# A change to a kernel

A Trainium2 kernel in raw Bass. Each change is traced through the code before it is run; then its result is given, and at the end why.

## The inputs

From the reference program:

~~~python
kernel_name = 'mk_gnn_preln_d4_gnn_r16_3ef119'
~~~

The reference program's inputs, by name, type and shape:

~~~text
x: float32 [6250, 128]
src: int32 [100000]
dst: int32 [100000]
edge_attr_32: float32 [100000, 32]
edge_attr_32_n2: float32 [100000, 32]
edge_attr_64: float32 [100000, 64]
edge_attr_64_n2: float32 [100000, 64]
edge_type_16: int32 [100000]
edge_weight: float32 [100000]
L0_gnn_eps: float32 [1]
L1_gnn_W_node: float32 [128, 128]
L1_gnn_b_node: float32 [128]
L1_gnn_conv_weight: float32 [3, 128, 128]
L1_gnn_w_ih: float32 [384, 128]
L1_gnn_w_hh: float32 [384, 128]
L1_gnn_b_ih: float32 [384]
L1_gnn_b_hh: float32 [384]
L2_gnn_weight: float32 [8, 128, 128]
L2_gnn_comp: float32 [16, 8]
L2_gnn_attn_w1: float32 [320, 128]
L2_gnn_attn_b1: float32 [128]
L2_gnn_attn_w2: float32 [128, 1]
L2_gnn_attn_b2: float32 [1]
L2_gnn_update: float32 [128, 128]
L3_gnn_W: float32 [128, 128]
L3_gnn_b: float32 [128]
~~~

## The kernel

This version passes the check below. Parts that the changes do not touch are left out, as marked.

~~~python
from contextlib import ExitStack, nullcontext
import concourse.bass as bass
from concourse import mybir
ALU = mybir.AluOpType
ACT = mybir.ActivationFunctionType
AX = mybir.AxisListType
F32 = mybir.dt.float32
BF16 = mybir.dt.bfloat16
I32 = mybir.dt.int32
U32 = mybir.dt.uint32
P = 128
D = 128
N = 6250
E = 100000
GN = 4
NG = -(-N // (P * GN))
NT = NG * GN
NP = NT * P
BLK = -(-N // P)
PAD_NODE = BLK * P - 1
R, B = 16, 8
LAYERS = 3
# ... lines 23 to 25 left out
BANK = 512
LN_EPS = 1e-5
TB = 112
NB = 7
ET = TB * NB
EP = ET * P
FULL = E // P
REST = E - FULL * P
# ... lines 34 to 43 stand in the diff
EW_N = E // EW_P
# ... lines 45 to 51 stand in the diff
C_MAX = (TB * P + (CH - 1) * BLK) // CH
T3_TB, T3_NB = 99, 8
T3 = T3_TB * T3_NB
S3 = T3 + BLK - 1
FULL3 = S3 // RD
ASIDE = T3 * KC
B4 = 4
HALF = NRD // 2
CHUNKS = NB * KC
PASS_L0, PASS_L1, PASS_L2, PASS_L3 = 0, 1, 1 + LAYERS, 2 + LAYERS
PASS_PLACE = PASS_L1
# ... lines 63 to 69 stand in the diff
def tile_at(step):
# ... lines 71 to 77 stand in the diff
        def sb(name, shape, dt=F32):
            return ctx.enter_context(nc.sbuf_tensor(name, shape, dt))
        def sem(name):
            return ctx.enter_context(nc.semaphore(name))
        def dram(name, shape, dt=F32):
            return nc.dram_tensor(name, shape, dt, kind="Internal").ap()
# ... lines 84 to 97 stand in the diff
        ident = sb("ident", [P, P])
        before = sb("before", [P, P])
        before_b = sb("before_b", [P, P], BF16)
# ... lines 101 to 107 stand in the diff
        tcol3 = sb("tcol3", [T3_TB, T3_NB])
        thr3 = sb("thr3", [T3_TB, T3_NB])
        X = sb("X", [P, NT, D])
        HNA = sb("HNA", [P, NT, W1])
        HN = HNA[:, :, 0:D]
        HTA = sb("HTA", [P, NT * W1])
        HT = HTA[:, 0:NP]
        acc3 = HTA[:, :].rearrange("p (t c) -> p t c", c=W1)
        HG = sb("HG", [P, GN, D])
        HS = sb("HS", [P, GN, D])
        gate = sb("gate", [P, T3_NB * SW // 2])
# ... lines 119 to 124 left out
        nbias = sb("nbias", [P, NT])
# ... lines 126 to 151 stand in the diff
        rows0 = 4 * EW_C * DE + EW_N
        rows = HTA[0:TB, rows0:rows0 + 2 * NB * P].rearrange("p (k b c) -> p k b c", k=2, b=NB)
# ... lines 154 to 182 stand in the diff
        pre_w = gate[0:BLK, 3 * BANK:3 * BANK + NB * P].rearrange("s (b c) -> s b c", b=NB)
        hi_f = gate[:, 0:ET]
# ... lines 185 to 190 left out
        rel3 = hs_t
        ix_d = ix_src
        b3_i = w_l[:, :].bitcast(I32)
        key3 = sb("key3", [T3_TB, T3_NB])
# ... lines 195 to 206 left out
        L3_rows = big[:, 0:SC * P].rearrange("p (c x) -> p c x", c=SC)
        bounds_w = big[0:BLK, SC * P:(SC + 2) * P].rearrange("s (k c) -> s k c", k=2)
        bb3 = gate[:, 0:S3]
        of_b3 = gate[0:BLK, S3:2 * S3]
        own3 = gate[:, S3:2 * S3]
        end3 = gate[:, 2 * S3:3 * S3]
# ... lines 213 to 218 stand in the diff
        b_hh = sb("b_hh", [P, 3])
# ... lines 220 to 232 left out
        ab2 = sb("ab2", [R, 1])
# ... lines 234 to 240 stand in the diff
        s_iota = sem("s_iota")
# ... lines 242 to 247 left out
        s_tabc = sem("s_tabc")
        s_x = [sem(f"s_x{k}") for k in range(XC)]
        s_w = sem("s_w")
        s_rdy = sem("s_rdy")
        s_tr = sem("s_tr")
# ... lines 253 to 258 stand in the diff
        s_ews = sem("s_ews")
        s_qst = sem("s_qst")
        s_qld = [sem("s_qld0"), sem("s_qld1")]
        s_qrdy = sem("s_qrdy")
# ... lines 263 to 265 left out
        s_pl = sem("s_pl")
# ... lines 267 to 274 left out
        s_sct = [sem(f"s_sct{q}") for q in range(4)]
# ... lines 276 to 282 left out
        s_g = [sem(f"s_g{u}") for u in range(RD)]
        s_mm = sem("s_mm")
# ... lines 285 to 290 left out
        s_hst = sem("s_hst")
# ... lines 292 to 304 left out
        s_aw = sem("s_aw")
        s_gs = sem("s_gs")
# ... lines 307 to 322 left out
        def stores(phase):
            return b("hst", phase)
# ... lines 325 to 330 left out
        def rounds(eng, r0, r1):
            return nullcontext(r0) if r1 == r0 + 1 else eng.Fori(r0, r1)
        def group(t, g):
# ... lines 334 to 339 stand in the diff
            for c in range(c0, c1):
                t = i * GN + c // 4
                if t < BLK:
# ... lines 343 to 348 stand in the diff
        def _(sp):
            for s in (s_hst, *s_ts):
                sp.sem_inc(s, 16)
            sp.wait_ge(s_pad, 1)
            for k in range(XC - 1):
                at = slice(k * XT, (k + 1) * XT)
# ... lines 355 to 390 left out
                .then_inc(s_zd, 16)
# ... lines 392 to 402 stand in the diff
                at = bass.ds(c * EW_C, EW_C)
                sp.dma_start(za[:, q, 0, :, :], z_dram[:, at, :]).then_inc(s_ewl[q], 16)
                sp.dma_start(za[:, q, 1, :, :], e_dram[:, at, :]).then_inc(s_ewl[q], 16)
# ... lines 406 to 413 left out
            def h_store(phase, src, ready, at):
                with sp.Fori(0, NG) as i:
                    sp.wait_ge(ready, i + at + 1)
# ... lines 417 to 432 stand in the diff
            t_out = t_rows.rearrange("(t p r) d -> p t (r d)", p=P, r=R)
            def table_out(h):
                def step(i):
                    for t in range(i * GN + 2 * h, min(BLK, i * GN + 2 * h + 2)):
                        for e in range(2):
                            sp.wait_ge(s_te[e], 1 + 2 * (t + 1))
                        sp.dma_start(t_out[:, t, :], t_buf[t % 2]).then_inc(s_ts[t % 2], 16)
                return step
            def rows_out(i):
# ... lines 442 to 447 stand in the diff
                sp.wait_ge(s_a6, b("a6", N3) + i + 1)
                sp.dma_start(out_of[:, bass.ds(i * GN, GN), :], HS[:]).then_inc(s_hst, 16)
            sp.wait_ge(s_a6, b("a6", N3) + NG)
# ... lines 451 to 453 left out
        def _(pool):
# ... lines 455 to 470 left out
            nc.gpsimd.iota(thr3[:], [[KC * T3_TB, T3_NB]], base=KC - 1, channel_multiplier=KC,
# ... lines 472 to 482 stand in the diff
                nc.gpsimd.tensor_tensor(rstd[:, at], var_e[:, at], mhalf[:], ALU.pow).then_inc(s_rs, 1)
                pool.wait_ge(s_rs, b("ln", phase) + i + 1)
                nc.gpsimd.tensor_tensor(nbias[:, at], nmean[:, at], rstd[:, at], ALU.mult).then_inc(s_ln, 1)
            placed = [0]
            def scatter(n):
                for c in range(placed[0], min(CHUNKS, placed[0] + n)):
                    v, k = divmod(c, KC)
                    nc.gpsimd.indirect_dma_start(
                        by_src, bass.IndirectOffsetOnAxis(ap=cix[:, c:c + 1], axis=0),
# ... lines 492 to 506 stand in the diff
                deviation(N0, i)
                if i < SC:
                    gather(E_w[:, i, :], ew_flat.rearrange("(t c) -> t c", c=P), tix[:, i:i + 1]).then_inc(s_tg[1], 16)
# ... lines 510 to 516 stand in the diff
                    pool.wait_ge(s_cix, done)
# ... lines 518 to 524 left out
            for c in range(2):
                gather(erps[:, c * D:(c + 1) * D], h_rows, eix_u[:, c:c + 1]).then_inc(s_eg, 16)
# ... lines 527 to 532 stand in the diff
                pool.wait_ge(s_sct[q], 16 * (CHUNKS // 4))
# ... lines 534 to 545 stand in the diff
            def unit():
                units[0] += 1
                pe.wait_ge(s_rdy, units[0])
# ... lines 549 to 567 stand in the diff
            def staircase(k0, k1, tb, nb, steps):
# ... lines 569 to 578 left out
            def by_step(k, of):
                for c in range(SC):
                    last = nc.tensor.transpose(two[:, k, c * P:(c + 1) * P], of(c), ident[:])
                return last
            def by_edge(k, tiles):
                unit()
                for t in range(NB):
                    at = t * TB if t < 4 else BANK + (t - 4) * TB
                    last = nc.tensor.transpose(two[:, k, at:at + TB], tiles[:, t, :], ident[0:TB, 0:TB])
                last.then_inc(s_tr, 1)
            def turn(dst, src, done):
                for j in range(GN):
                    last = nc.tensor.transpose(ps[:, dst, j * P:(j + 1) * P], src(j), ident[:])
                last.then_inc(done, 1)
            def new_h(j):
                return dS[:, j * P:(j + 1) * P]
# ... lines 595 to 607 stand in the diff
                nc.tensor.transpose(ps[:, 5, l * D:(l + 1) * D], ih_raw[:, l, :], ident[:])
                nc.tensor.transpose(ps[:, 6, l * D:(l + 1) * D], hh_raw[:, l, :], ident[:])
            nc.tensor.transpose(ps[:, 7, 0:D], l3_raw, ident[:]).then_inc(s_tr, 1)
# ... lines 611 to 670 left out
            def ordered_half(k, h, i):
                for rr in range(HALF):
                    one_round(k, h * HALF + rr, D, lambda r, u, rr=rr: order(i, rr, u))
            for l in range(LAYERS):
                pe.wait_ge(s_a10, b("a10", G0 + l))
# ... lines 676 to 686 stand in the diff
                added((k + 1) * S)
# ... lines 688 to 743 left out
            for k in range(2):
                mm(two[:, 2 + k, 0:BANK], bounds_w[:, k, :], of_b3[:, 0:BANK])
                last = mm(two[:, 2 + k, BANK:S3], bounds_w[:, k, :], of_b3[:, BANK:S3])
# ... lines 747 to 753 stand in the diff
                pe.wait_ge(s_a7, b("a7", N2) + i)
                for j in range(GN):
                    last = mm(ps[:, 0, j * D:(j + 1) * D], HT[:, bass.ds((i * GN + j) * P, P)], upd[:])
# ... lines 757 to 774 left out
        def _(dve):
# ... lines 776 to 783 left out
                def turn(self, i, steps):
                    self.k, self.at = 0, i * steps
                def leave(self, turns, steps):
                    assert self.k == steps
                    self.base, self.k, self.at = self.base + turns * steps, 0, 0
# ... lines 789 to 793 left out
            def signal(s):
                V.memset(note[:, noted[0]:noted[0] + 1], 0.0).then_inc(s, 1)
                noted[0] += 1
            units = [0]
            def ready(ins):
                ins.then_inc(s_rdy, 1)
            def unit_done():
                units[0] += 1
                dve.wait_ge(s_tr, units[0])
# ... lines 803 to 814 left out
            V.tensor_scalar(ident[:], irow[:], icol[:], None, ALU.is_equal)
# ... lines 816 to 835 stand in the diff
                for j in range(GN):
# ... lines 837 to 849 left out
            for i in range(NG):
                if i * GN % XT == 0:
                    k = min(i * GN // XT, XC - 1)
# ... lines 853 to 867 stand in the diff
            with dve.Fori(0, NG) as i:
                dve.wait_ge(s_hg, b("ln", LN0) + i + 1)
                V.scalar_tensor_tensor(xg3(i), group(HN, i), eps1[:], xg3(i), ALU.mult, ALU.add).then_inc(s_init, 1)
# ... lines 871 to 882 left out
            def one_round(k, r, ahead, acc, n, of, weight, blocks, extra=None, steps=RD):
                _, at_b = nc.values_load_multi_w_load_instructions(
                    blocks[0:1, bass.ds(r * RD, steps)], engines=[mybir.EngineType.DVE],
                    min_val=0, max_val=BLK - 1,
                    skip_runtime_bounds_check_because="a block of the staircase lies in 0 to BLK - 1 by its construction")
                for u in range(steps):
                    s = r * RD + u
                    if u < ahead:
                        build(k, (u + LEAD) % MR, s + LEAD, of, weight)
                    dve.wait_ge(s_mm, k * S + s + 1)
                    dve.wait_ge(s_add, SLOTS + k * S + s)
                    to = acc[:, bass.ds(at_b[u], 1), 0:n].rearrange("p t d -> p (t d)")
                    V.tensor_tensor(to, to, ps[:, u % SLOTS, 0:n], ALU.add).then_inc(s_add, 1)
# ... lines 896 to 905 stand in the diff
                link(V.tensor_reduce(ew_r[:], za[:, q, 0, :, :], AX.X, ALU.add))
                V.tensor_copy(ew_t[:, bass.ds(c * EW_C, EW_C)], ew_r[:]).then_inc(s_ewc, 1)
# ... lines 908 to 918 left out
            gather_pass(PASS_L0, 0, SORT_AT, X, D, rel, w_l, b_i)
# ... lines 920 to 926 stand in the diff
            link(V.tensor_copy(rows[:, 1], rows_i[:, 1]))
# ... lines 928 to 937 stand in the diff
            V.tensor_copy(ihT, ps[:, 5, 0:3 * D])
            V.tensor_copy(hhT[:], ps[:, 6, 0:3 * D])
            ready(V.tensor_copy(w3T[:], ps[:, 7, 0:D]))
# ... lines 941 to 959 left out
            def lanes(t, n, m):
                return t.rearrange("s (b c) -> s b c", c=1).broadcast_to((n, t.shape[1], m))
# ... lines 962 to 973 left out
            V.tensor_copy(pre_w, lanes(c_pre[:], BLK, P))
# ... lines 975 to 986 stand in the diff
            dve.wait_ge(s_tg[1], 16 * SC)
# ... lines 988 to 1005 left out
            def place(r, u):
# ... lines 1007 to 1012 left out
                    return
# ... lines 1014 to 1025 stand in the diff
                    V.tensor_copy(pos[:, bass.ds(j * PB, PB)], pos_f[:]).then_inc(s_pos, 1)
            def places(j, q):
                at = bass.ds(j * B4, B4)
# ... lines 1029 to 1032 left out
                def over(t):
                    return t[:, bass.ds(v, 1), :].broadcast_to((P, KC, HB))
# ... lines 1035 to 1048 left out
            for l in range(LAYERS):
# ... lines 1050 to 1067 left out
                else:
                    def order_and_relation(r, u, k=k):
# ... lines 1070 to 1075 stand in the diff
                ph = G0 + l
                def gru_n(i):
# ... lines 1078 to 1123 left out
            ready(V.tensor_scalar(adiag[:], ident[0:R, 0:R], alog[:, 1:2], None, ALU.mult))
# ... lines 1125 to 1144 stand in the diff
            V.memset(G[:, :, D:W1], 1.0)
            lead_in(PASS_L2, rel, None)
# ... lines 1147 to 1159 stand in the diff
            unit_done()
# ... lines 1161 to 1163 left out
            link(V.tensor_scalar(own3, own3, icol[:], None, ALU.is_le))
# ... lines 1165 to 1184 stand in the diff
                dve.wait_ge(s_a3, b("a3", N2) + i + 1)
                for j in range(GN):
                    at = bass.ds(i * GN + j, 1)
                    ins = V.scalar_tensor_tensor(tS[:, j * D:(j + 1) * D], ps[:, 0, j * D:(j + 1) * D],
# ... lines 1189 to 1197 left out
            lead_in(PASS_L3, rel3, None)
# ... lines 1199 to 1205 stand in the diff
            def n3_y(i):
                dve.wait_ge(s_a1, b("a1", N3) + i)
                for j in range(GN):
                    at = bass.ds(i * GN + j, 1)
                    ins = V.scalar_tensor_tensor(HG[:, j, :], acc3[:, at, 0:D].rearrange("p t d -> p (t d)"),
# ... lines 1211 to 1213 left out
            def n3_out(i):
# ... lines 1215 to 1217 left out
                for j in range(GN):
                    ins = V.tensor_tensor(HS[:, j, :], ps[:, 0, j * D:(j + 1) * D], b3[:], ALU.add)
# ... lines 1220 to 1223 left out
        def _(act):
# ... lines 1225 to 1236 left out
            act.dma_start(key_i[0:FULL - (NB - 1) * TB, NB - 1:NB],
                         lasts[(NB - 1) * TB:FULL, P - 1:P], allow_slow_non_contiguous=True).then_inc(s_key, 16)
            def tile_table(to, name):
# ... lines 1240 to 1253 stand in the diff
                    if free:
# ... lines 1255 to 1303 left out
            for l in range(LAYERS):
# ... lines 1305 to 1342 left out
                else:
                    unrolled([(0, copy_in(ph)), (4, table_odd(0)), (0, gates_rz), (4, table_odd(1)), (0, gate_n),
# ... lines 1345 to 1355 stand in the diff
                A.copy(HTA[:, lo:hi], zf[:, 0:1].broadcast_to((P, hi - lo))).then_inc(s_zero, 1)
# ... lines 1357 to 1378 left out
~~~

## The check

Each version is built for the chip and then run in the instruction-level simulator with its race detector on. The run must end, and the outputs must be finite and agree with the reference within bounds. A version can fail by a data race, a semaphore race, a deadlock, NaN or inf, wrong values, a read of memory that it has not written, or a refusal by the build. The simulator fills memory that was never written with NaN and refuses most reads of bytes that still belong to an earlier tile. The race detector takes semaphore waits and drains, with what follows from them, as order. Queue order serves between TensorE's matmuls and transposes, except in the row-tile case below; on another engine it does not order a compute instruction's write after an earlier compute instruction's read, whatever the distance. It also counts as data races, when nothing orders them, two engines on one PSUM bank and 32-partition quadrant, reads included; two matmuls from different row tiles of one tiling mode into one bank and quadrant; and two Pool instructions in which different Q7 cores both read or both write the same 16 partitions, the cores being counted from each operand's start partition. A wait on an engine's compute instruction covers its earlier compute instructions. Most reads of SBUF or PSUM bytes last written under another tensor's name are refused, padding included.

## Change 1, to the kernel above

~~~diff
--- before.py
+++ after.py
@@ -34,10 +34,14 @@
 S = ET + BLK - 1
 RD = 32
 NRD = S // RD
+RING = 64
+FEED = ET // RD
+ROW_B, ROW_SLOT = 0, 32
+QA = 16
 SC = 7
 SW = SC * P
-LEAD = 8
-MR = 16
+LEAD = 4
+MR = 8
 SLOTS = 4
 W1 = D + 1
 EW_P, EW_C = 125, 16
@@ -45,7 +49,6 @@
 EW_CHUNKS = EW_N // EW_C
 PB = 8
 PLACES = ET // PB
-QB = 16
 CH = 4
 KC = P // CH
 HB = BLK + 1
@@ -63,7 +66,7 @@
 PASS_ORDER = {PASS_L1 + 1: (0, 4), PASS_L1 + 2: (4, NB)}
 SORT_AT = 1
 PLACE_AT = 1
-KEY3_AT, LIST3_AT = 8, 14
+KEY3_AT, LIST3_AT, LAST_AHEAD = 8, 14, 22
 XT, XC = 3 * GN, 4
 LN0, N0, G0, G1, G2, N2, N3 = range(7)
 SCT = {G0: 0, G1: 5, G2: 13}
@@ -71,7 +74,7 @@
     t = step * 2 * TB // (HALF * RD)
     return t if (step + 1) * 2 * TB // (HALF * RD) > t else None
 def gnn_kernel(nc, a, out):
-    assert S == NRD * RD
+    assert S == NRD * RD and BLK + 8 <= RING <= BLK + RD and RING & RING - 1 == 0
     assert NB * C_MAX <= ASIDE and C_MAX <= P * KC and T3 * KC + NB * P * KC < 1 << 17
     assert NRD % 2 == 0 and T3_TB <= P
     with ExitStack() as ctx:
@@ -84,14 +87,13 @@
         h_rows = dram("h_rows", (NP, D))
         t_rows = dram("t_rows", (BLK * P * R, D))
         tab_i = dram("tab_i", (ET, 3 * P), I32)
-        tab_w = dram("tab_w", (ET, P))
+        tab_d = dram("tab_d", (ET, 2 * P), I32)
         ew_flat = dram("ew_flat", (EP,))
         q_flat = dram("q_flat", (ET * BLK,))
         by_src = dram("by_src", (ASIDE + NB * P * KC, CH))
         ps = ctx.enter_context(nc.psum_tensor("ps", [P, 8, BANK], F32))
         two = ps[:, :, :].rearrange("p (k b) c -> p k (b c)", b=2)
         irow = sb("irow", [P, P])
-        irow_b = sb("irow_b", [P, P], BF16)
         srow = sb("srow", [P, SW])
         tcol = sb("tcol", [P, NB])
         icol = sb("icol", [P, 1])
@@ -101,7 +103,6 @@
         ones = sb("ones", [P, P])
         ones_b = sb("ones_b", [P, P], BF16)
         zf = sb("zf", [P, P])
-        cst = sb("cst", [2, 3, P], I32)
         before4 = sb("before4", [BLK, HB])
         ccol = sb("ccol", [P, KC])
         aside = sb("aside", [P, NB])
@@ -126,26 +127,24 @@
         mhalf = sb("mhalf", [P, GN])
         inv_s = sb("inv_s", [P, NT])
         big = sb("big", [P, R * D])
-        G = sb("G", [P, RD, W1])
+        G = sb("G", [P, RING, W1])
         M = sb("M", [P, MR, P])
         g_flat = G[:, :, :].rearrange("p u c -> p (u c)")
-        m_flat = M[:, :, :].rearrange("p u c -> p (u c)")
+        cst = g_flat[0:2, 0:3 * P].bitcast(I32).rearrange("p (k c) -> p k c", k=3)
         rel = sb("rel", [P, S])
-        ix_src = sb("ix_src", [P, S3], U32)
-        ix_t = sb("ix_t", [P, S], U32)
+        ix_src = sb("ix_src", [P, T3], U32)
         w_l = sb("w_l", [P, S3])
         b_i = sb("b_i", [P, S], I32)
-        rl = sb("rl", [P, S], BF16)
+        rl = sb("rl", [P, ET], BF16)
         key_i = sb("key_i", [P, NB], I32)
         key_f = sb("key_f", [P, NB])
         tix = sb("tix", [P, SC], U32)
         cmp = gate[:, :].bitcast(BF16).rearrange("p (b s) -> p b s", s=SW)
-        T = HTA[:, 0:SC * 3 * P].rearrange("p (c x) -> p c x", c=SC)
+        T = HTA[:, 0:SC * 2 * P].rearrange("p (c x) -> p c x", c=SC)
         T_i = T.bitcast(I32)
-        T_w = gate[:, 0:SC * P].rearrange("p (c x) -> p c x", c=SC)
         E_w = gate[:, BANK:BANK + SC * P].rearrange("p (c x) -> p c x", c=SC)
-        bb = m_flat[:, 0:S]
-        src_s = m_flat[:, S:2 * S]
+        bb = g_flat[:, RD * W1:RD * W1 + S]
+        tau = g_flat[:, RD * W1 + S:RD * W1 + 2 * S]
         za = HTA[0:EW_P, 0:4 * EW_C * DE].rearrange("p (q k c d) -> p q k c d", q=2, k=2, d=DE)
         ew_t = HTA[0:EW_P, 4 * EW_C * DE:4 * EW_C * DE + EW_N]
         ew_r = sb("ew_r", [EW_P, EW_C])
@@ -154,29 +153,33 @@
         rows_i = rows.bitcast(I32)
         hs_row = gate[0:TB, 0:NB * P].rearrange("p (b c) -> p b c", b=NB)
         hs_i = hs_row.bitcast(I32)
+        src_row = gate[0:TB, 2 * NB * P:3 * NB * P].rearrange("p (b c) -> p b c", b=NB)
+        rl_row = src_row
+        rl_i = rl_row.bitcast(I32)
+        src_f = gate[:, 3 * NB * P:3 * NB * P + ET]
         hs_eq = gate[0:TB, NB * P:NB * P + NB * P // 2].bitcast(BF16).rearrange("p (b c) -> p b c", b=NB)
         hs_t = sb("hs_t", [P, S3])
-        pk = sb("pk", [P, S])
+        pk = sb("pk", [P, ET])
         pos = sb("pos", [P, ET], I32)
+        ix_t = pos[:].bitcast(U32)
         cnt = sb("cnt", [TB, 2 * NRD, NB])
-        Q = sb("Q", [TB, NB, BLK])
+        Q = gate[0:TB, 5 * BANK:5 * BANK + NB * BLK].rearrange("p (b h) -> p b h", b=NB)
         c_i = sb("c_i", [BLK, NB], I32)
         c_f = sb("c_f", [BLK, NB])
         c_all = sb("c_all", [BLK, 1])
         c_rest = sb("c_rest", [BLK, NB])
         c_pre = sb("c_pre", [BLK, NB])
         starts = sb("starts", [P, NB, HB])
-        shift = sb("shift", [P, NB, HB])
+        shift = gate[:, 6 * BANK:6 * BANK + NB * HB].rearrange("p (b h) -> p b h", b=NB)
         jump = sb("jump", [P, NB, HB])
         first3 = sb("first3", [P, BLK])
         bounds = sb("bounds", [BLK, 2])
         cix = sb("cix", [P, CHUNKS], U32)
         chunks = sb("chunks", [P, NB, P])
-        sorting = sb("sorting", [P, QB * BLK * 2 + PB * BLK + PB * BLK * 2])
-        Qb = sorting[:, 0:2 * QB * BLK].rearrange("p (q c) -> p q c", q=2)
-        pq = sorting[:, 2 * QB * BLK:(2 * QB + 2 * PB) * BLK].rearrange("p (q c) -> p q c", q=2)
-        oh = sorting[:, (2 * QB + 2 * PB) * BLK:(2 * QB + 3 * PB) * BLK].bitcast(BF16) \
-            .rearrange("p (q c) -> p q c", q=2)
+        sorting = sb("sorting", [P, 4 * B4 * P])
+        Qb = sorting[:, 0:2 * PB * BLK].rearrange("p (q c) -> p q c", q=2)
+        pq = sorting[:, 2 * PB * BLK:4 * PB * BLK].rearrange("p (q c) -> p q c", q=2)
+        oh = sorting[:, 4 * PB * BLK:5 * PB * BLK].bitcast(BF16).rearrange("p (q c) -> p q c", q=2)
         pos_f = sb("pos_f", [P, PB])
         wide = big[0:BLK, 0:2 * NB * P].rearrange("s (k b c) -> s k b c", k=2, b=NB)
         all_w = big[0:BLK, 2 * NB * P:2 * NB * P + P]
@@ -213,6 +216,7 @@
         pk3 = gate[:, 2 * S3:3 * S3].bitcast(I32)
         low3 = gate[:, 3 * S3:4 * S3].bitcast(I32)
         low3_f = gate[:, 2 * S3:3 * S3]
+        tau3 = gate[:, 3 * S3:4 * S3]
         hhT = sb("hhT", [P, 3 * D])
         wc = sb("wc", [P, LAYERS, 3 * D])
         b_ih = sb("b_ih", [P, 3])
@@ -234,7 +238,9 @@
         ahid = tS[0:R, 0:2 * D].rearrange("p (k d) -> p k d", k=2)
         alog = sb("alog", [R, 2])
         a_l = pk
-        by_rel = sorting[:, 0:RD * R].rearrange("p (s r) -> p s r", r=R)
+        by_rel = sorting[:, 0:4 * QA * R].rearrange("p (k s r) -> p k s r", k=4, r=R)
+        rows3 = sorting[0:T3_TB, 4 * QA * R:4 * QA * R + T3_NB * P].rearrange("p (b c) -> p b c", b=T3_NB)
+        ix3_i = gate[:, 0:T3].bitcast(I32)
         adiag = sb("adiag", [R, R])
         alpha = sb("alpha", [P, R])
         note = sb("note", [P, 16])
@@ -253,6 +259,8 @@
         s_tix = sem("s_tix")
         s_tg = [sem("s_tg0"), sem("s_tg1"), sem("s_tg2")]
         s_list = sem("s_list")
+        s_ix = sem("s_ix")
+        s_rows3 = sem("s_rows3")
         s_rows = sem("s_rows")
         s_ewl = [sem("s_ewl0"), sem("s_ewl1")]
         s_ewc = sem("s_ewc")
@@ -334,6 +342,8 @@
             return t[:, bass.ds(g * GN, GN), :]
         def feat(g):
             return HT[:, bass.ds(g * GN * P, GN * P)]
+        def uses(u):
+            return -(-(ET - u) // RD)
         def bank(k, n=GN * P):
             return ps[:, k, 0:n]
         def table_parts(i, c0, c1):
@@ -343,6 +353,7 @@
                     yield t, c % 4
         PARTS = ((0, 4), (4, 10), (10, 16))
         N_LOADS = 26
+        TABLES = 14
         block = ctx.enter_context(nc.Block())
         rows_of = h_rows.rearrange("(t p) d -> p t d", p=P)
         @block.sync
@@ -392,11 +403,8 @@
             with sp.Fori(0, NG) as i:
                 sp.wait_ge(s_hg, b("ln", LN0) + i + 1)
                 sp.dma_start(rows_of[:, bass.ds(i * GN, GN), :], group(HN, i)).then_inc(s_hst, 16)
-            sp.wait_ge(s_tabc, 16 * 12)
             sp.wait_ge(s_list, 1)
-            for k in range(2):
-                sp.dma_start(rows_i[:, k], tab_i[:, k * P:(k + 1) * P].rearrange("(b p) c -> p b c", p=TB)) \
-                    .then_inc(s_rows, 16)
+            sp.dma_start(rl_i, tab_i[:, 2 * P:3 * P].rearrange("(b p) c -> p b c", p=TB)).then_inc(s_rows, 16)
             z_dram = a["edge_attr_64_n2"].rearrange("(p c) d -> p c d", p=EW_P)
             e_dram = a["edge_attr_64"].rearrange("(p c) d -> p c d", p=EW_P)
             def ew_load(c, q):
@@ -417,16 +425,15 @@
                     sp.dma_start(rows_of[:, bass.ds(i * GN, GN), :], src(i)).then_inc(s_hst, 16)
             h_store(N0, lambda i: HS[:], s_a6, b("a6", N0))
             sp.wait_ge(s_qrdy, 1)
-            sp.dma_start(q_flat.rearrange("(b p h) -> p b h", p=TB, h=BLK), Q[:]).then_inc(s_qst, 16)
+            sp.dma_start(q_flat.rearrange("(b p h) -> p b h", p=TB, h=BLK), Q).then_inc(s_qst, 16)
             sp.wait_ge(s_qst, 16)
-            q_of = q_flat.rearrange("(j c) -> j c", c=QB * BLK)
+            q_of = q_flat.rearrange("(j c) -> j c", c=PB * BLK)
             def q_load(j, q):
-                sp.dma_start(Qb[:, q, :], q_of[bass.ds(j, 1), :].broadcast_to((P, QB * BLK))) \
+                sp.dma_start(Qb[:, q, :], q_of[bass.ds(j, 1), :].broadcast_to((P, PB * BLK))) \
                     .then_inc(s_qld[q], 16)
-            for q in range(2):
-                q_load(q, q)
-            for j in range(2, ET // QB):
-                sp.wait_ge(s_pl, (j - 1) * (QB // PB))
+            for j in range(PLACES):
+                if j >= 2:
+                    sp.wait_ge(s_pl, j - 1)
                 q_load(j, j % 2)
             for l in range(LAYERS - 1):
                 h_store(G0 + l, lambda i: HS[:], s_a6, b("a6", G0 + l))
@@ -442,6 +449,10 @@
                 sp.wait_ge(s_hg, b("ln", G2) + i + 1)
                 sp.dma_start(rows_of[:, i * GN:(i + 1) * GN, :], HG[:]).then_inc(s_hst, 16)
             unrolled([(4, table_out(0)), (2, rows_out), (4, table_out(1))])
+            for q in range(4):
+                sp.wait_ge(s_sct[q], 16 * (CHUNKS // 4))
+            sp.dma_start(rows3, by_src[0:ASIDE].rearrange("(b p c) k -> p b (c k)", b=T3_NB, p=T3_TB)) \
+                .then_inc(s_rows3, 16)
             h_store(N2, lambda i: group(HN, i), s_hg, b("ln", N2))
             out_of = out[0:NN_FULL * P].rearrange("(t p) d -> p t d", p=P)
             with sp.Fori(0, NG - 1) as i:
@@ -472,11 +483,13 @@
                            allow_small_or_imprecise_dtypes=True).then_inc(s_iota, 1)
             def gather(to, table, ix):
                 return nc.gpsimd.indirect_dma_start(to, None, table, bass.IndirectOffsetOnAxis(ap=ix, axis=0))
-            def gather_pass(k, s0, s1, table, ix):
-                for s in range(s0, s1):
-                    if s % 4 == 0 and k * S + s + 4 - RD > 0:
-                        pool.wait_ge(s_mm, k * S + s + 4 - RD)
-                    gather(G[:, s % RD, 0:D], table, ix[:, s:s + 1]).then_inc(s_g[s % RD], 16)
+            def gather_pass(k, t0, t1, table, ix):
+                for t in range(t0, t1):
+                    if t % 4 == 0 and t + 3 >= RING:
+                        pool.wait_ge(s_mm, k * S + t + 3 - RING + BLK)
+                    elif t % 4 == 0 and t >= RD:
+                        pool.wait_ge(s_mm, k * S + t + 4 - RD)
+                    gather(G[:, t % RING, 0:D], table, ix[:, t:t + 1]).then_inc(s_g[t % RD], 16)
             def deviation(phase, i):
                 at = slice(i * GN, (i + 1) * GN)
                 pool.wait_ge(s_var, b("ln", phase) + i + 1)
@@ -492,15 +505,16 @@
                         chunks[:, v, k * CH:(k + 1) * CH], None).then_inc(s_sct[c % 4], 16)
                 placed[0] = min(CHUNKS, placed[0] + n)
             pool.wait_ge(s_tix, 1)
-            pool.wait_ge(s_tabc, 16 * 12)
+            pool.wait_ge(s_tabc, 16 * TABLES)
             for i in range(NG):
                 if i < SC:
-                    gather(T_i[:, i, :], tab_i, tix[:, i:i + 1]).then_inc(s_tg[0], 16)
-                    gather(T_w[:, i, :], tab_w, tix[:, i:i + 1]).then_inc(s_tg[0], 16)
+                    gather(T_i[:, i, :], tab_d, tix[:, i:i + 1]).then_inc(s_tg[0], 16)
                 deviation(LN0, i)
+            pool.wait_ge(s_ix, 1)
+            pool.wait_ge(s_hst, 16 * stores(N0))
+            gather_pass(PASS_L0, 0, RD // 2, h_rows, ix_src)
             pool.wait_ge(s_list, 1)
-            pool.wait_ge(s_hst, 16 * stores(N0))
-            gather_pass(PASS_L0, 0, S, h_rows, ix_src)
+            gather_pass(PASS_L0, RD // 2, ET, h_rows, ix_src)
             pool.wait_ge(s_ews, 32)
             pool.wait_ge(s_cnt, 1)
             for i in range(NG):
@@ -510,7 +524,7 @@
             for l in range(LAYERS):
                 ph = G0 + l
                 pool.wait_ge(s_hst, 16 * stores(ph))
-                gather_pass(PASS_L1 + l, 0, S, h_rows, ix_src)
+                gather_pass(PASS_L1 + l, 0, ET, h_rows, ix_src)
                 if PASS_L1 + l in PASS_ORDER:
                     done = PASS_ORDER[PASS_L1 + l][1]
                     pool.wait_ge(s_zd, 16)
@@ -527,6 +541,7 @@
             scatter(CHUNKS)
             for q in range(2):
                 pool.wait_ge(s_ts[q], 16 * (1 + (BLK + 1 - q) // 2))
+            pool.wait_ge(s_ix, 2)
             gather_pass(PASS_L2, 0, LIST3_AT * RD - RD, t_rows, ix_t)
             pool.wait_ge(s_tix, 2)
             for q in range(4):
@@ -534,12 +549,12 @@
             for c in range(SC):
                 gather(L3_rows[:, c, :], by_src[0:ASIDE].rearrange("(t c) k -> t (c k)", c=KC),
                        tix[:, c:c + 1]).then_inc(s_tg[2], 16)
-            gather_pass(PASS_L2, LIST3_AT * RD - RD, S, t_rows, ix_t)
+            gather_pass(PASS_L2, LIST3_AT * RD - RD, ET, t_rows, ix_t)
             for i in range(NG):
                 deviation(N2, i)
-            pool.wait_ge(s_list, 2)
+            pool.wait_ge(s_ix, 3)
             pool.wait_ge(s_hst, 16 * stores(N3))
-            gather_pass(PASS_L3, 0, S3, h_rows, ix_d)
+            gather_pass(PASS_L3, 0, T3, h_rows, ix_d)
         @block.tensor
         def _(pe):
             units = [0]
@@ -549,19 +564,29 @@
             def mm(dst, lhsT, rhs, start=True, stop=True):
                 return nc.tensor.matmul(dst, lhsT, rhs, start=start, stop=stop, skip_group_check=True)
             def one_round(k, r, n, extra=None, steps=RD):
+                slots = b_i if k != PASS_L3 else b3_i
+                tiles = ET if k != PASS_L3 else T3
+                _, at_g = nc.values_load_multi_w_load_instructions(
+                    slots[ROW_SLOT:ROW_SLOT + 1, bass.ds(r * RD, steps)], engines=[mybir.EngineType.PE],
+                    min_val=0, max_val=RING - 1,
+                    skip_runtime_bounds_check_because="a slot is a tile's number modulo RING")
                 for u in range(steps):
                     s = r * RD + u
-                    if k == PASS_L2:
-                        pe.wait_ge(s_gs, s + 1)
-                    else:
-                        pe.wait_ge(s_g[u], 16 * (k * NRD + r + 1))
+                    if not (isinstance(s, int) and s >= tiles):
+                        if k == PASS_L2:
+                            pe.wait_ge(s_gs, s + 1)
+                        else:
+                            pe.wait_ge(s_g[u], 16 * (k * uses(u) + r + 1))
                     pe.wait_ge(s_add, k * S + s + 1)
                     pe.wait_ge(s_m, k * S + s + 1)
-                    mm(ps[:, u % SLOTS, 0:n], M[:, u % MR, :], G[:, u, 0:n]).then_inc(s_mm, 1)
+                    rows_u = G[:, bass.ds(at_g[u], 1), 0:n].rearrange("p t d -> p (t d)")
+                    mm(ps[:, u % SLOTS, 0:n], M[:, u % MR, :], rows_u).then_inc(s_mm, 1)
                     if extra:
                         extra(r, u)
             def gather_pass(k, r0, r1, n, extra=None):
-                with rounds(pe, r0, r1) as r:
+                with rounds(pe, r0, min(r1, FEED)) as r:
+                    one_round(k, r, n, extra)
+                for r in range(max(r0, FEED), r1):
                     one_round(k, r, n, extra)
             def added(steps):
                 pe.wait_ge(s_add, SLOTS + steps)
@@ -595,13 +620,15 @@
             for s in (s_a1, s_a3, s_a5, s_a9, s_pm):
                 pe.sem_inc(s, 1)
             staircase(0, 4, TB, NB, S)
+            by_edge(2, src_row)
             unit()
-            for k in range(3):
+            for k in range(2):
                 last = by_step(k, lambda c: T[:, c, k * P:(k + 1) * P])
-            by_step(3, lambda c: T_w[:, c, :]).then_inc(s_tr, 1)
+            last.then_inc(s_tr, 1)
             gather_pass(PASS_L0, 0, SORT_AT, D)
             by_edge(2, rows[:, 0])
             by_edge(3, hs_row)
+            by_edge(2, rl_row)
             unit()
             for l in range(LAYERS):
                 nc.tensor.transpose(ps[:, 4, l * D:(l + 1) * D], conv_raw[:, l, :], ident[:])
@@ -676,11 +703,10 @@
                 k = PASS_L1 + l
                 if k == PASS_PLACE:
                     gather_pass(k, 0, PLACE_AT, D)
-                    gather_pass(k, PLACE_AT, NRD - 1, D, place)
-                    gather_pass(k, NRD - 1, NRD, D, place)
+                    gather_pass(k, PLACE_AT, NRD, D, place)
                 elif k == PASS_L1 + 1:
-                    with pe.Fori(0, 2) as i:
-                        ordered_half(k, i, i)
+                    for h in range(2):
+                        ordered_half(k, h, h)
                 else:
                     for h in range(2):
                         ordered_half(k, h, 2 + h)
@@ -747,7 +773,11 @@
             last.then_inc(s_tr, 1)
             gather_pass(PASS_L2, KEY3_AT, LIST3_AT, W1)
             unit()
-            by_step(2, lambda c: L3_rows[:, c, :]).then_inc(s_tr, 1)
+            by_step(2, lambda c: L3_rows[:, c, :])
+            for t in range(T3_NB):
+                at = t * T3_TB if t < 5 else BANK + (t - 5) * T3_TB
+                last = nc.tensor.transpose(two[:, 3, at:at + T3_TB], rows3[:, t, :], ident[0:T3_TB, 0:T3_TB])
+            last.then_inc(s_tr, 1)
             gather_pass(PASS_L2, LIST3_AT, NRD, W1)
             added((PASS_L2 + 1) * S)
             def n2_mm(i):
@@ -816,20 +846,25 @@
             V.tensor_scalar(before[:], irow[:], icol[:], None, ALU.is_gt)
             V.tensor_scalar(before_b[:], irow[:], icol[:], None, ALU.is_gt)
             V.tensor_scalar(before4[:], irow[0:BLK, 0:HB], icol[0:BLK, :], 4.0, ALU.is_gt, ALU.mult)
-            link(V.tensor_copy(irow_b[:], irow[:]))
-            def steps_of(key, tb, nb, steps, k0, k1, to_b, to_bb):
+            link(V.memset(note[:], 0.0))
+            def steps_of(key, tb, nb, steps, k0, k1, to_b, to_bb, tau):
                 for t in range(nb):
                     ins = V.tensor_scalar(cmp[0:tb, t, :], srow[0:tb, :], key[0:tb, t:t + 1], None, ALU.is_gt)
                 ready(ins)
                 unit_done()
                 V.tensor_scalar(tix[:], ps[:, k1, 0:SC], float(tb * nb - 1), None, ALU.min).then_inc(s_tix, 1)
                 link(V.scalar_tensor_tensor(to_bb, two[:, k0, 0:steps], -1.0, srow[:, 0:steps], ALU.mult, ALU.add))
-                link(V.tensor_copy(to_b, to_bb))
+                V.tensor_copy(to_b[ROW_B:ROW_B + 32, :], to_bb[ROW_B:ROW_B + 32, :])
+                at = slice(ROW_SLOT, ROW_SLOT + 32)
+                link(V.scalar_tensor_tensor(tau[at, 0:steps], to_bb[at, :], -1.0, srow[at, 0:steps],
+                                            ALU.mult, ALU.add))
+                link(V.tensor_copy(to_b[at, :], tau[at, 0:steps]))
+                link(V.tensor_single_scalar(to_b[at, :], to_b[at, :], RING - 1, ALU.bitwise_and))
             dve.wait_ge(s_key, 32)
             link(V.tensor_single_scalar(key_i[0:TB, :], key_i[0:TB, :], 7, ALU.logical_shift_right))
             link(V.tensor_copy(key_f[0:TB, :], key_i[0:TB, :]))
             link(V.tensor_tensor(key_f[0:TB, :], key_f[0:TB, :], tcol[0:TB, :], ALU.add))
-            steps_of(key_f, TB, NB, S, 0, 4, b_i[:], bb)
+            steps_of(key_f, TB, NB, S, 0, 4, b_i, bb, tau)
             def norm_step(ph, i):
                 norm.turn(i, 2)
                 dve.sem_inc(s_hold[1], 1)
@@ -853,15 +888,17 @@
                     dve.wait_ge(s_x[k], 16 if k < XC - 1 else 32)
                 norm_step(LN0, i)
             norm.leave(NG, 2)
-            dve.wait_ge(s_tg[0], 16 * 2 * SC)
-            ready(V.tensor_copy(T, T_i))
+            dve.wait_ge(s_rows, 32)
+            ready(V.tensor_copy(src_row, rows_i[:, 1]))
+            unit_done()
+            V.tensor_copy(ix_src[:, 0:4 * TB], two[:, 2, 0:4 * TB])
+            link(V.tensor_copy(ix_src[:, 4 * TB:ET], two[:, 2, BANK:BANK + ET - 4 * TB]))
+            signal(s_ix)
+            dve.wait_ge(s_tg[0], 16 * SC)
+            ready(V.tensor_copy(T[:, :, 0:P], T_i[:, :, 0:P]))
             unit_done()
             V.scalar_tensor_tensor(rel[:], bb, -float(P), two[:, 0, 0:S], ALU.mult, ALU.add)
-            link(V.tensor_copy(src_s, two[:, 1, 0:S]))
-            V.tensor_copy(ix_src[:, 0:S], src_s)
-            V.scalar_tensor_tensor(ix_t[:], src_s, float(R), two[:, 2, 0:S], ALU.mult, ALU.add)
-            V.tensor_copy(rl[:], two[:, 2, 0:S])
-            link(V.tensor_copy(w_l[:, 0:S], two[:, 3, 0:S]))
+            link(V.tensor_copy(w_l[:, 0:S], two[:, 1, 0:S]))
             signal(s_list)
             dve.wait_ge(s_w, 16 * N_LOADS)
             link(V.tensor_scalar(eps1[:], eps_c[:], 1.0, None, ALU.add))
@@ -896,10 +933,10 @@
                     if extra:
                         extra(r, u)
             def gather_pass(k, r0, r1, acc, n, of, weight, blocks, extra=None):
-                with rounds(dve, r0, min(r1, NRD - 1)) as r:
+                with rounds(dve, r0, min(r1, FEED)) as r:
                     one_round(k, r, RD, acc, n, of, weight, blocks, extra)
-                if r1 == NRD:
-                    one_round(k, NRD - 1, RD - LEAD, acc, n, of, weight, blocks, extra)
+                for r in range(max(r0, FEED), r1):
+                    one_round(k, r, RD if r < NRD - 1 else RD - LEAD, acc, n, of, weight, blocks, extra)
             def ew_chunk(c, q, turn):
                 dve.wait_ge(s_ewl[q], 32 * (turn + 1))
                 link(V.tensor_tensor(za[:, q, 0, :, :], za[:, q, 0, :, :], za[:, q, 1, :, :], ALU.mult))
@@ -920,7 +957,7 @@
             def from_pair(to, k):
                 V.tensor_copy(to[:, 0:4 * TB], two[:, k, 0:4 * TB])
                 return V.tensor_copy(to[:, 4 * TB:ET], two[:, k, BANK:BANK + ET - 4 * TB])
-            dve.wait_ge(s_rows, 32)
+            dve.wait_ge(s_rows, 48)
             link(V.tensor_single_scalar(hs_i, rows_i[:, 1], 7, ALU.logical_shift_right))
             link(V.tensor_scalar(rows_i[:, 1], rows_i[:, 1], P - 1, P, ALU.bitwise_and, ALU.bitwise_or))
             V.tensor_copy(rows[:, 0], rows_i[:, 0])
@@ -928,10 +965,14 @@
             ready(V.scalar_tensor_tensor(rows[:, 0], rows[:, 0], 2.0 * P, rows[:, 1], ALU.mult, ALU.add))
             link(V.tensor_copy(hs_row, hs_i))
             signal(s_rdy)
+            link(V.tensor_copy(rl_row, rl_i))
             unit_done()
-            from_pair(pk, 2)
+            link(from_pair(pk, 2))
+            signal(s_rdy)
             unit_done()
-            link(from_pair(hs_t, 3))
+            from_pair(hs_t, 3)
+            unit_done()
+            link(from_pair(rl, 2))
             signal(s_rdy)
             unit_done()
             V.tensor_copy(convT, ps[:, 4, 0:3 * D].rearrange("p (l d) -> p l d", l=LAYERS))
@@ -975,12 +1016,12 @@
             link(V.tensor_copy(all_w, c_all[:].broadcast_to((BLK, P))))
             signal(s_rdy)
             unit_done()
-            V.tensor_copy(Q[:], ps[0:TB, 7, 0:NB * BLK].rearrange("p (b h) -> p b h", b=NB)).then_inc(s_qrdy, 1)
+            V.tensor_copy(Q, ps[0:TB, 7, 0:NB * BLK].rearrange("p (b h) -> p b h", b=NB)).then_inc(s_qrdy, 1)
             V.tensor_copy(starts[:], ps[:, 6, 0:NB * HB].rearrange("p (b h) -> p b h", b=NB))
             V.tensor_copy(first3[:], ps[:, 4, 0:BLK])
             V.tensor_copy(bounds[:, 0:1], ps[0:BLK, 4, BLK:HB])
             V.tensor_tensor(bounds[:, 1:2], c_all[:], ps[0:BLK, 4, BLK:HB], ALU.add)
-            link(V.tensor_copy(shift[:], ps[:, 5, 0:NB * HB].rearrange("p (b h) -> p b h", b=NB)))
+            link(V.tensor_copy(shift, ps[:, 5, 0:NB * HB].rearrange("p (b h) -> p b h", b=NB)))
             V.tensor_copy(jump[:, :, 0:1], shift[:, :, 0:1])
             V.tensor_tensor(jump[:, :, 1:BLK], shift[:, :, 1:BLK], shift[:, :, 0:BLK - 1], ALU.subtract)
             link(V.tensor_tensor(jump[:, :, BLK], aside[:], shift[:, :, BLK - 1], ALU.subtract))
@@ -1014,12 +1055,11 @@
                 if u % PB == 0:
                     one_hots(j, v)
                 if u % PB == 6:
-                    q, half = v // 2, v % 2
+                    half = v % 2
                     at = pq[:, half, :]
                     dve.wait_ge(s_rk, j + 1)
-                    dve.wait_ge(s_qld[q], 16 * (i + 1))
-                    V.tensor_tensor(at, ps[:, 4 + half, 0:PB * BLK],
-                                    Qb[:, q, half * PB * BLK:(half + 1) * PB * BLK], ALU.add).then_inc(s_pl, 1)
+                    dve.wait_ge(s_qld[half], 16 * (i * (RD // PB // 2) + v // 2 + 1))
+                    V.tensor_tensor(at, ps[:, 4 + half, 0:PB * BLK], Qb[:, half, :], ALU.add).then_inc(s_pl, 1)
                     dve.wait_ge(s_pl, j + 1)
                     link(V.tensor_tensor(at, at, oh[:, half, :], ALU.mult))
                     link(V.tensor_reduce(pos_f[:], at.rearrange("p (k c) -> p k c", k=PB), AX.X, ALU.add))
@@ -1070,6 +1110,10 @@
                         order(PASS_ORDER[k][0] // 2 + r // HALF, r % HALF, u)
                         if k == PASS_L1 + 2:
                             relation(r, u)
+                            if r == FEED and u == 0:
+                                link(V.tensor_copy(src_f, ix_src[:, 0:ET]))
+                                link(V.scalar_tensor_tensor(ix_t, src_f, float(R), rl[:], ALU.mult, ALU.add))
+                                signal(s_ix)
                     for r in range(NRD):
                         one_round(k, r, RD if r < NRD - 1 else RD - LEAD, *args, order_and_relation)
                     link.leave(1, link.k)
@@ -1125,20 +1169,22 @@
             unit_done()
             link(V.tensor_copy(alpha[:], ps[:, 4, 64:64 + R]))
             link.leave(1, link.k)
-            def attention(r):
-                at = bass.ds(r * RD, RD)
+            def attention(q, to):
+                at = bass.ds(q * QA, QA)
                 def over(t):
-                    return t.rearrange("p (s r) -> p s r", s=1).broadcast_to((P, RD, R))
-                link(V.tensor_tensor(by_rel, lanes(rl[:, at], P, R), over(srow[:, 0:R]), ALU.is_equal))
-                link(V.tensor_tensor(by_rel, by_rel, over(alpha[:]), ALU.mult))
-                V.tensor_reduce(a_l[:, at], by_rel, AX.X, ALU.add).then_inc(s_aw, 1)
+                    return t.rearrange("p (s r) -> p s r", s=1).broadcast_to((P, QA, R))
+                link(V.tensor_tensor(by_rel[:, to], lanes(rl[:, at], P, R), over(srow[:, 0:R]), ALU.is_equal))
+                link(V.tensor_tensor(by_rel[:, to], by_rel[:, to], over(alpha[:]), ALU.mult))
+                V.tensor_reduce(a_l[:, at], by_rel[:, to], AX.X, ALU.add).then_inc(s_aw, 1)
             def attention_ahead(r0):
                 def extra(r, u):
-                    if u == 8 and not (isinstance(r, int) and r + 1 >= NRD):
-                        link.turn(r - r0, 2)
-                        attention(r + 1)
+                    if u % QA == 8:
+                        if u < QA:
+                            link.turn(r - r0, 4)
+                        attention(2 * r + 4 + u // QA, u // QA)
                 return extra
-            attention(0)
+            for q in range(4):
+                attention(q, q)
             link.leave(1, link.k)
             for q in range(2):
                 dve.wait_ge(s_ts[q], 16 * (1 + (BLK + 1 - q) // 2))
@@ -1147,13 +1193,13 @@
             dve.wait_ge(s_zero, 1 + NG * LAYERS)
             args = (HNA, W1, rel, None, b_i)
             gather_pass(PASS_L2, 0, KEY3_AT, *args, attention_ahead(0))
-            link.leave(KEY3_AT, 2)
+            link.leave(KEY3_AT, 4)
             link(V.tensor_tensor(under, first3[0:T3_TB, 1:BLK].rearrange("p (t h) -> p t h", t=1)
                                  .broadcast_to((T3_TB, T3_NB, BLK - 1)),
                                  lanes(thr3[:], T3_TB, BLK - 1), ALU.is_le))
             link(V.tensor_reduce(key3[:], under, AX.X, ALU.add))
             link(V.tensor_tensor(key3[:], key3[:], tcol3[:], ALU.add))
-            steps_of(key3, T3_TB, T3_NB, S3, 2, 6, b3_i, bb3)
+            steps_of(key3, T3_TB, T3_NB, S3, 2, 6, b3_i, bb3, tau3)
             V.tensor_scalar(of_b3, bb3[0:BLK, :], icol[0:BLK, :], None, ALU.is_equal)
             link(V.tensor_scalar(bounds_w, lanes(bounds[:], BLK, P), float(CH), None, ALU.mult))
             signal(s_rdy)
@@ -1165,20 +1211,29 @@
             link(V.scalar_tensor_tensor(own3, end3, icol[:], own3, ALU.is_gt, ALU.mult))
             link.leave(1, link.k)
             gather_pass(PASS_L2, KEY3_AT, LIST3_AT, *args, attention_ahead(KEY3_AT))
-            link.leave(LIST3_AT - KEY3_AT, 2)
+            link.leave(LIST3_AT - KEY3_AT, 4)
             dve.wait_ge(s_tg[2], 16 * SC)
+            dve.wait_ge(s_rows3, 16)
             signal(s_rdy)
             unit_done()
             link(V.tensor_copy(pk3, two[:, 2, 0:S3]))
             link(V.tensor_single_scalar(low3, pk3, 2 * P - 1, ALU.bitwise_and))
-            link(V.tensor_single_scalar(ix_d[:].bitcast(I32), pk3, 8, ALU.logical_shift_right))
             link(V.tensor_copy(low3_f, low3))
             link(V.tensor_tensor(low3_f, low3_f, own3, ALU.mult))
-            link(V.tensor_scalar(rel3[:], low3_f, float(P), None, ALU.subtract))
-            signal(s_list)
+            V.tensor_scalar(rel3[:], low3_f, float(P), None, ALU.subtract)
+            V.tensor_copy(ix3_i[:, 0:5 * T3_TB], two[:, 3, 0:5 * T3_TB])
+            link(V.tensor_copy(ix3_i[:, 5 * T3_TB:T3], two[:, 3, BANK:BANK + 3 * T3_TB]))
+            link(V.tensor_single_scalar(ix_d[:].bitcast(I32), ix3_i, 8, ALU.logical_shift_right))
+            signal(s_ix)
             link.leave(1, link.k)
-            gather_pass(PASS_L2, LIST3_AT, NRD, *args, attention_ahead(LIST3_AT))
-            link.leave(NRD - 1 - LIST3_AT, 2)
+            gather_pass(PASS_L2, LIST3_AT, LAST_AHEAD, *args, attention_ahead(LIST3_AT))
+            link.leave(LAST_AHEAD - LIST3_AT, 4)
+            def last_attention(r, u):
+                if u == 8 and 2 * (r + 2) < ET // QA:
+                    attention(2 * (r + 2), 0)
+            for r in range(LAST_AHEAD, NRD):
+                one_round(PASS_L2, r, RD if r < NRD - 1 else RD - LEAD, *args, last_attention)
+            link.leave(1, link.k)
             dve.wait_ge(s_add, SLOTS + (PASS_L2 + 1) * S)
             def n2_x(i):
                 first.turn(i, 2)
@@ -1199,7 +1254,7 @@
             dve.wait_ge(s_zero, 1 + NG * (LAYERS + 1))
             with dve.Fori(0, FULL3) as r:
                 one_round(PASS_L3, r, RD, acc3, W1, rel3, None, b3_i)
-            one_round(PASS_L3, FULL3, 0, acc3, W1, rel3, None, b3_i, steps=S3 - FULL3 * RD)
+            one_round(PASS_L3, FULL3, S3 - FULL3 * RD - LEAD, acc3, W1, rel3, None, b3_i, steps=S3 - FULL3 * RD)
             dve.wait_ge(s_add, SLOTS + PASS_L3 * S + S3)
             link(V.tensor_scalar(inv_s[:], acc3[:, :, D], 1.0, None, ALU.max))
             link(V.reciprocal(inv_s[:], inv_s[:]))
@@ -1240,14 +1295,20 @@
                 act.dma_start(to[0:FULL, :], a[name][0:FULL * P].rearrange("(t c) -> t c", c=P)).then_inc(s_tabc, 16)
                 act.dma_start(to[FULL:FULL + 1, 0:REST],
                              a[name][FULL * P:E].rearrange("(t c) -> t c", t=1)).then_inc(s_tabc, 16)
+            tile_table(tab_d[:, 0:P], "dst")
+            tile_table(tab_d[:, P:2 * P].bitcast(F32), "edge_weight")
+            act.dma_start(tab_d[FULL:FULL + 1, :].rearrange("t (k c) -> t k c", k=2)[:, :, REST:P],
+                         cst[0:1, 1:3, 0:P - REST]).then_inc(s_tabc, 16)
+            act.dma_start(tab_d[FULL + 1:ET, :], cst[:, 1:3, :].rearrange("t k c -> t (k c)")).then_inc(s_tabc, 16)
             for k, name in enumerate(("dst", "src", "edge_type_16")):
                 tile_table(tab_i[:, k * P:(k + 1) * P], name)
-            tile_table(tab_w, "edge_weight")
             act.dma_start(tab_i[FULL:FULL + 1, :].rearrange("t (k c) -> t k c", k=3)[:, :, REST:P],
                          cst[0:1, :, 0:P - REST]).then_inc(s_tabc, 16)
             act.dma_start(tab_i[FULL + 1:ET, :], cst[:, :, :].rearrange("t k c -> t (k c)")).then_inc(s_tabc, 16)
-            act.dma_start(tab_w[FULL:FULL + 1, REST:P], zf[0:1, 0:P - REST]).then_inc(s_tabc, 16)
-            act.dma_start(tab_w[FULL + 1:ET, :], zf[0:ET - FULL - 1, :]).then_inc(s_tabc, 16)
+            act.wait_ge(s_tabc, 16 * TABLES)
+            for k in range(2):
+                act.dma_start(rows_i[:, k], tab_i[:, k * P:(k + 1) * P].rearrange("(b p) c -> p b c", p=TB)) \
+                    .then_inc(s_rows, 16)
             def normalise(ph, dst, free=None):
                 def step(i):
                     hold(s_ln, b("ln", ph) + i + 1)
@@ -1345,11 +1406,15 @@
                               (2, normalise(G2, into_hg, hg_used)), (3, next_copy), (4, table_odd(2))])
             act.wait_ge(s_att, 1)
             A.activation(alog[:, 1:2], alog[:, 0:1], ACT.Sigmoid, bias=ab2[:]).then_inc(s_att, 1)
-            with act.Fori(0, NRD) as r:
-                act.wait_ge(s_aw, r + 1)
-                for u in range(RD):
-                    act.wait_ge(s_g[u], 16 * (PASS_L2 * NRD + r + 1))
-                    A.mul(G[:, u, 0:D], G[:, u, 0:D], a_l[:, bass.ds(r * RD + u, 1)]).then_inc(s_gs, 1)
+            def attend(i, n):
+                for u in range(n):
+                    if u % QA == 0:
+                        act.wait_ge(s_aw, i * (RING // QA) + u // QA + 1)
+                    act.wait_ge(s_g[u % RD], 16 * (PASS_L2 * uses(u % RD) + i * (RING // RD) + u // RD + 1))
+                    A.mul(G[:, u, 0:D], G[:, u, 0:D], a_l[:, bass.ds(i * RING + u, 1)]).then_inc(s_gs, 1)
+            with act.Fori(0, ET // RING) as i:
+                attend(i, RING)
+            attend(ET // RING, ET % RING)
             def clean3(i):
                 lo, hi = i * GN * W1, (i + 1) * GN * W1
                 act.wait_ge(s_a3, b("a3", N2) + min(NG, i + 2))
~~~

### Trace

1. The diff, in order:
 - Constants: RING=64, FEED=784//32=24, LEAD 4, MR 8, QA=16, LAST_AHEAD=22.
 - Tables: `tab_w` goes; `tab_d` (dst, weight) comes.
 - SBUF: `G` gets 64 slots. `cst`, `bb` and `tau` become views of G; `Q`, `shift`, `src_row`, `rl_row`, `src_f` and `tau3` are views of gate; `ix_t` is a view of `pos`; `sorting` shrinks and holds `by_rel` and `rows3`.
 - Semaphores: `s_ix` and `s_rows3` are added.
 - Sync: rl load, smaller `q_load`, `rows3` load.
 - Pool: one gather per tile. TensorE: slot from a register. Vector: slots in `steps_of`, new transposes, attention in sixteens.
 - ACT: 14 table DMAs, `rows_i` loads, 784 multiplies.

2. Ring reuse. Does a gather overwrite a tile still needed? Tile j serves steps up to j+48.
 - t=0..28: no `s_mm` wait, and the slots are fresh.
 - t=32: waits k*S+4. t=60: 63<64, so the `elif` waits k*S+32.
 - t=64: waits k*S+64+3-64+49 = k*S+52. Tile 3's last step is 51, so 52 matmuls cover it.
 - t=780: waits k*S+768, and tile 719 ends at step 767.
 
 Liveness: step 767 needs only tile 767, which is issued before 780. A new pass starts after `s_hst` or `s_ts`, which follow the previous pass.

3. `s_g[t % RD]` now serves t and t+32 in different slots. Can both be in flight? At t=32 the wait on 4 matmuls means TensorE already waited for tiles 0..3. At t=64, 52 matmuls cover tiles 32..35. In L2 `s_mm` follows `s_gs`, which follows the ACT wait on `s_g`. So each count has one producer outstanding. The Trainium skill (DMA page) warns that two DMAs in flight on one semaphore can satisfy a wait early; that does not occur here.

4. Counts. `uses(u)` is 25 for u<16 and 24 otherwise. Step 783 (r=24, u=15) waits 16*(25k+25), exactly the pass total. Steps 784..831 are Python integers, because rounds 24 and 25 are unrolled, so the wait is skipped. `ordered_half(k, h, h)` also uses integers. For L3, steps 768..791 wait: u=16..23 needs 5*24+25, and tiles 784..791 supply the 25th. TensorE's L3 loop is left out; if it is the local `gather_pass` up to FULL3=26, rounds 24 and 25 are integers. A dynamic loop there would ask too much at round 24, but no printed line shows one.

5. Slot numbers. `tau = srow - bb` is the tile number, masked with 63 into rows 32..63 of `b_i`. Both SBUF inputs start at partition 32, one quadrant. TensorE reads row 32 after `unit()` for `src_row`, issued after `steps_of`. For L3, `b3_i` aliases `w_l`, whose last use is before L2. Row 0 still holds blocks. Values stay in 0..63.

6. Views in G. `cst` is columns 0..383, slots 0 to 2. Five `tile_table` calls give 10 DMAs, and four pads make 14=TABLES; Pool waits 224 before any gather, so all reads of `cst` have landed. `bb` is 4128:4960 and `tau` 4960:5792, slots 32 to 44. Pool gathers only tiles 0..15 before `s_list`, and that signal follows the last read of `bb`. `tab_d` takes `cst` rows 1:3 for dst and weight padding; the writer of `cst` is left out, and a src pad equal to PAD_NODE with type 0 fits both uses.

7. Early lists. ACT issues `rows_i` after 224; Vector waits `s_rows` 32, copies to `src_row`, and TensorE transposes it to banks 4 and 5. Vector read `ps[:, 4]` for `tix` earlier and signals afterwards. Columns 0:448 and 512:848 yield 784 indices. The rl load needs `s_list`, hence cannot raise `s_rows` before the wait on 32; the later wait is 48. The three `by_edge` units after round 0 match three readies, and `pk` is linked out of bank pair 2 before `rl_row` reuses it.

8. Gate. `rl_row` is 1792:2688 and `Q` 2560:2903; the rl transpose ended first. `pre_w` ends at 2432, `shift` is 3072:3422. `src_f` is 2688:3472 of 3584. It overlaps Q, whose store completed before the `q_load` that Vector waited on. `shift` feeds `jump` in the printed lines. `tau3` ends at 3360.

9. `ix_t` in `pos`. Is ordering over at r=24? The last half starts at round 13 with tiles from 672; 112 tiles take about 6.5 rounds, to about round 20. At round 24 `pos` is free as far as printed lines tell. The linked `src_f` copy covers earlier Vector reads, and `s_ix` 2 gates Pool.

10. Sorting area and Q. `Qb` 0:784, `pq` to 1568, `oh` to 1960, inside 2048. Load j waits `s_pl` j-1, which frees buffer j-2. Place j=4i+v waits 16*(2i+v//2+1): j=0 wants 16, j=5 wants 48 on half 1 (loads 1, 3, 5), and j=97 (i=24, v=1) wants 784=16*49. All agree.

11. Attention. Chunks 0..3 lead; rounds 0..21 make 4..47; round 22 makes 48; total 49. ACT's remainder at i=12 waits `s_aw` 49. Four links per round match `link.leave(…, 4)`. Is `by_rel[:, 0]` rewritten before its reduce ended? The u=24 links of the same round, and the `s_add` waits, are later Vector completions and cover that reduce. ACT multiplies in place, and TensorE waits `s_gs`.

12. `rows3` is 1024:2048, beside `by_rel`. Its load waits all `s_sct` and comes after the G2 stores, so past ordering. Eight transposes of 99 columns fit 495 and 297 in banks 6 and 7, outside banks 0..3. Vector waits `s_rows3` before readying. `ix3_i` overwrites `bb3`, no longer read; `s_ix` 3 gates Pool.

13. M with 8 slots: building step s+4 overwrites step s-4, and Vector has waited for s-1. L3's tail builds 8-4=4 ahead. The `memset` of `G[:, :, D:W1]` fills the ones of all 64 slots, and no gather touches them.

14. Space: G adds 16512 bytes; M, `ix_t`, `Q`, `shift`, `cst`, `sorting`, `irow_b` and trims return 15252. Growth is about 1.3 KB; the total cannot be formed. Signals shown stay under the 16 columns of `note`.

15. Weighing: no printed line gives a certain fault. The riskiest new access is a ring slot rewritten at t≥64, closed by `pool.wait_ge(s_mm, k * S + t + 3 - RING + BLK)`. Residual doubt lies in the unseen L3 loop of TensorE, the unseen `cst` fill and the space. The forecast is a pass.

Verdict before the run: it passes the check (chance of passing: 75 in 100).

### Result

The version passed the check. It also gave the right result on a Trainium2 chip.

## Why change 1 passed

A near version failed with a semaphore race:

~~~text
SemaphoreRace: Pool (I-810) increments semaphore 154:s_g0 from 16 to 32 and is not ordered after PE (I-16990)'s wait for it >= 16, which can be met by Pool (I-713) (incremented it to 16) and also by this update: on hardware the wait may pass after either.
~~~

From that version to this one (the hunks that bear on the fault; 6 others are left out):

~~~diff
--- before.py
+++ after.py
@@ -488,4 +488,6 @@
                     if t % 4 == 0 and t + 3 >= RING:
                         pool.wait_ge(s_mm, k * S + t + 3 - RING + BLK)
+                    elif t % 4 == 0 and t >= RD:
+                        pool.wait_ge(s_mm, k * S + t + 4 - RD)
                     gather(G[:, t % RING, 0:D], table, ix[:, t:t + 1]).then_inc(s_g[t % RD], 16)
             def deviation(phase, i):
~~~

The easiest place to break is the pair of moduli in `gather(G[:, t % RING, 0:D], ...).then_inc(s_g[t % RD], 16)`. G has 64 slots but there are only 32 semaphores, so tile 32 enters a fresh slot while raising the same semaphore as tile 0. Slot reuse alone asks for no wait until t=64.

The passing version adds `elif t % 4 == 0 and t >= RD: pool.wait_ge(s_mm, k * S + t + 4 - RD)`. At t=32 in the first pass Pool waits for 4 matmuls. Matmul u of these is issued after TensorE's wait on `s_g[u]`, u = 0 to 3, so the second increment of each is ordered behind the first wait. From t=64 the slot wait asks for 52 matmuls, which also covers the waits for tiles 32 to 35.

The near version lacks the `elif`. The message says that `s_g0` rises from 16 to 32 unordered after TensorE's wait for >= 16. The two Pool instructions are likely the gathers of tiles 0 and 32 of the first pass.

The deciding rule comes from the message: a wait must not be satisfiable by a later, unordered update. The DMA skill page gives the harm: partial increments of two DMAs in flight can fill a count before the first has landed. The near version on a chip: not run.

The trace in hindsight. The forecast was right. Step 3 decided it: it asked whether t and t+32 can both be in flight on one semaphore, and closed that with the wait at t=32 and the 52 matmuls at t=64. Step 15 named the slot wait as the riskiest access, whereas the near run failed on the semaphore wait. Step 4 left TensorE's last-pass loop open, step 6 the fill of `cst`, and step 14 the space total (growth recounts to 16512 - 15252 = 1260 bytes). Step 9 leaned on ordering code that is partly left out. The pass settles these for the checker, and the correct chip run shows a right result there.

To carry over. When a gather ring gains more slots than it has semaphores, check the semaphore's reuse apart from the slot's: the next DMA on a semaphore must be ordered after the consumer's wait for the previous one, or after the increments which that wait counts, even if it writes a fresh slot.
